# A change to a kernel

A Trainium2 kernel in Tile for eight cores. Each change is traced through the code before it is run; then its result is given, and at the end why.

## The inputs

From the reference program:

~~~python
kernel_name = 'mk_xattn_ffn_d1_seqx_r4_d72ffb'
~~~

The reference program's inputs, by name, type and shape, before any split over the cores:

~~~text
x: bfloat16 [8, 112, 512]
ctx_2048: bfloat16 [8, 375, 512]
L0_xattn_q_w: bfloat16 [512, 512]
L0_xattn_q_b: bfloat16 [512]
L0_xattn_k_w: bfloat16 [512, 512]
L0_xattn_k_b: bfloat16 [512]
L0_xattn_v_w: bfloat16 [512, 512]
L0_xattn_v_b: bfloat16 [512]
L0_xattn_k_img_w: bfloat16 [512, 512]
L0_xattn_k_img_b: bfloat16 [512]
L0_xattn_v_img_w: bfloat16 [512, 512]
L0_xattn_v_img_b: bfloat16 [512]
L0_xattn_o_w: bfloat16 [512, 512]
L0_xattn_o_b: bfloat16 [512]
L0_xattn_norm_q_w: bfloat16 [512]
L0_xattn_norm_k_w: bfloat16 [512]
L0_xattn_norm_k_img_w: bfloat16 [512]
L0_ffn_W1: bfloat16 [8, 512, 1024]
L0_ffn_b1: bfloat16 [8, 1024]
L0_ffn_W2: bfloat16 [8, 1024, 1024]
L0_ffn_b2: bfloat16 [8, 1024]
L0_ffn_W3: bfloat16 [8, 1024, 512]
L0_ffn_b3: bfloat16 [8, 512]
L0_ffn_Wg: bfloat16 [512, 8]
L0_ffn_bg: bfloat16 [8]
~~~

## The kernel

This version passes the check below.

~~~python
import contextlib
from concourse import mybir
import concourse.bass as bass
from concourse.masks import make_identity, make_upper_triangular
G = [list(range(8))]
AF = mybir.ActivationFunctionType
ALU = mybir.AluOpType
BF = mybir.dt.bfloat16
F32 = mybir.dt.float32
F16 = mybir.dt.float16
I32 = mybir.dt.int32
NOSYNC = mybir.DependencyInfo(mybir.DependencyClass.NoSync, mybir.DependencyReason.DATA)
L, D, H, NE = 112, 512, 1024, 8
T = 375
NIMG = 257
TT = [(0, 128), (128, 128), (256, 119)]
SHIFT = 1024.0
MARK = 4096.0
CAP = 32
MAIN = 8 * CAP
OVS = [32, 64, 128]
WX = ["q", "k_img", "k", "v_img", "v"]
def input_shard_spec():
    s = ("core_a", "core_b", "hbm")
    spec = {"x": (s, None, None), "ctx_2048": (s, None, None)}
    for n, d in (("W1", 3), ("b1", 2), ("W2", 3), ("b2", 2), ("W3", 3)):
        spec["L0_ffn_" + n] = (s,) + (None,) * (d - 1)
    for n in WX:
        spec["L0_xattn_%s_w" % n] = (s, None)
    return spec
def kernel(tc, ins, outs):
    nc = tc.nc
    A = {k[len("L0_xattn_"):]: v for k, v in ins.items() if k.startswith("L0_xattn_")}
    Fp = {k[len("L0_ffn_"):]: v for k, v in ins.items() if k.startswith("L0_ffn_")}
    with tc.sbuf_pool(name="sb", bufs=1) as sb, tc.sbuf_pool(name="wk", bufs=3) as wk, \
            tc.psum_pool(name="ps", bufs=8) as pp:
        wt = {nm: sb.tile([128, 8, 4, 64], BF, name="wt_" + nm) for nm in WX[:3]}
        wtv = sb.tile([128, 8, 2, 4, 64], BF, name="wtv")
        xg = [sb.tile([L, 8, 256], BF, name="xg%d" % i) for i in range(2)]
        mall = sb.tile([L, 8, NE], BF, name="mall")
        mallr = sb.tile([L, 8, NE], BF, name="mallr")
        goty = [sb.tile([128, D], BF, name="goty%d" % k) for k in range(2)]
        goto = sb.tile([128, OVS[-1] // 16, D], BF, name="goto")
        res = [sb.tile([L, 8, 256], BF, name="res%d" % i) for i in range(2)]
        lands = [wt[nm][:] for nm in WX[:3]] + [wtv[:], mall[:], mallr[:], goto[:]] \
            + [t[:] for p in (xg, res, goty) for t in p]
        with tc.collective(replica_groups=G, shared_outs=lands, sems=15) as cc:
            body(nc, tc, cc, ins, outs, A, Fp, sb, wk, pp, wt, wtv, xg, mall, mallr, goty, goto, res)
def body(nc, tc, cc, ins, outs, A, Fp, sb, wk, pp, wt, wtv, xg, mall, mallr, goty, goto, res):
    sems = list(cc.sems)
    gota = [wt[nm][0:L].rearrange("p r c o -> p r (c o)") for nm in ("q", "k_img")]
    xgr = res
    def bank(dt=F32):
        return pp.tile([128, 512 if dt == F32 else 1024], dt, name="bank", tag="bank")
    def send(dst, src, sem, **kw):
        return cc.remote_dma_broadcast_einops(dst, src, remote_sem=sem, **kw)
    AG = dict(repeat="R p f -> S p R f")
    A2A = dict(rearrange="R p S f -> S p R f")
    nc.scalar.preload_act_table_set("natural_log_exp_and_others")
    own = sb.tile([128, 3, D], BF, name="own")
    xb = sb.tile([L + 1, D], BF, name="xb")
    x = xb[0:L]
    ctx = sb.tile([128, 3, D], BF, name="ctx")
    cd = ins["ctx_2048"][0]
    def load_own(q, i):
        q.dma_start(out=own[64 * (i % 2):64 * (i % 2) + 64, i // 2, :], in_=A[WX[i] + "_w"][:, :])
    load_own(nc.sync, 0)
    load_own(nc.scalar, 1)
    nc.sync.dma_start(out=x, in_=ins["x"][0])
    load_own(nc.scalar, 2)
    nc.scalar.dma_start(out=ctx[:, 0:2, :], in_=cd[0:256].rearrange("(a p) c -> p a c", p=128))
    nc.sync.dma_start(out=ctx[0:119, 2, :], in_=cd[256:375])
    qrow = sb.tile([4, 128], BF, name="qrow")
    groups = [[("kib", A["k_img_b"], 4), ("nki", A["norm_k_img_w"], 4), ("nq", A["norm_q_w"], 4),
               ("kb", A["k_b"], 4), ("nk", A["norm_k_w"], 4)],
              [("vb", A["v_b"], 4), ("vib", A["v_img_b"], 4), ("ob", A["o_b"], 4),
               ("b1", Fp["b1"][0], 8), ("b2", Fp["b2"][0], 8)]]
    ident = sb.tile([128, 128], BF, name="ident")
    make_identity(nc, ident[:])
    iot = sb.tile([L, 128], F16, name="iot")
    pick = sb.tile([4, 4, L], BF, name="pick")
    nc.gpsimd.memset(pick[:], 1.0)
    nc.gpsimd.affine_select(out=pick[:], in_=pick[:], compare_op=ALU.is_equal, fill=0.0, base=0,
                            pattern=[[-1, 4], [0, L]], channel_multiplier=1)
    early = nc.gpsimd.iota(iot[:], [[1, 128]], base=-int(SHIFT), channel_multiplier=0,
                           allow_small_or_imprecise_dtypes=True)
    rows, R = [], {}
    with tc.issue_after(early.ins):
        nc.gpsimd.dma_start(out=qrow[:], in_=A["q_b"].rearrange("(a p) -> a p", p=128))
    for g, items in enumerate(groups):
        t = sb.tile([sum(n for _, _, n in items), 128], BF, name="rows%d" % g)
        r0 = 0
        for i, (nm, ap, n) in enumerate(items):
            with tc.issue_after(early.ins):
                (nc.sync if g or i > 2 else nc.gpsimd).dma_start(out=t[r0:r0 + n, :], in_=ap.rearrange("(a p) -> a p", p=128))
            R[nm] = (g, r0)
            r0 += n
        rows.append(t)
        if g == 0:
            load_own(nc.sync, 3)
            load_own(nc.sync, 4)
    wo = sb.tile([128, 4, D], BF, name="wo")
    nc.sync.dma_start(out=wo[:], in_=A["o_w"].rearrange("(a p) c -> p a c", p=128))
    wg = sb.tile([128, 4, NE], BF, name="wg")
    nc.sync.dma_start(out=wg[:], in_=Fp["Wg"].rearrange("(a p) n -> p a n", p=128))
    nc.sync.dma_start(out=xb[L:L + 1, :], in_=A["o_b"].rearrange("(a p) -> a p", a=1))
    bgrow = sb.tile([1, NE], BF, name="bgrow")
    nc.sync.dma_start(out=bgrow[:], in_=Fp["bg"].rearrange("(a p) -> a p", a=1))
    b3 = sb.tile([NE, D], BF, name="b3")
    nc.sync.dma_start(out=b3[:], in_=Fp["b3"][:, :])
    ones = sb.tile([128, 512], BF, name="ones")
    nc.vector.memset(ones[:], 1.0)
    inv512 = sb.tile([128, 128], BF, name="inv512")
    nc.vector.memset(inv512[:], 1.0 / 512)
    inv16 = sb.tile([128, 1], BF, name="inv16")
    nc.vector.memset(inv16[:], 1.0 / 16)
    epsq = sb.tile([128, 1], F32, name="epsq")
    nc.vector.memset(epsq[:], 1e-6)
    epsk = sb.tile([128, 1], F32, name="epsk")
    nc.vector.memset(epsk[:], 32e-6)
    epsl = sb.tile([128, 1], F32, name="epsl")
    nc.vector.memset(epsl[:], 1e-5)
    def fill(n, after=None):
        warm = bank()
        with tc.issue_after(after.ins) if after is not None else contextlib.nullcontext():
            for _ in range(n):
                last = nc.tensor.matmul(warm[:], ones[:, 0:128], ones[:], start=True, stop=True)
        return last
    fill(5)
    def rsqrt(out, in_, eps, n):
        t = wk.tile([128, L], F32, name="lnv")
        tt = t[0:n, 0:in_.shape[1]]
        nc.scalar.activation(tt, in_, AF.Ln, bias=eps[0:n])
        nc.scalar.activation(out, tt, AF.Exp, scale=-0.5)
    U = sb.tile([128, 128], BF, name="U")
    make_upper_triangular(nc, U[:], 1.0, diag=False)
    na = len(OVS) + 2
    thr = sb.tile([1, na - 1], F32, name="thr")
    for k, n in enumerate(OVS + [896]):
        nc.vector.memset(thr[:, k:k + 1], float(n))
    def layernorm(xin, xout):
        st = wk.tile([L, 6], F32, name="bnst")
        mv = wk.tile([L, 2], F32, name="bnmv")
        nc.vector.bn_stats(st[:], xin)
        nc.vector.bn_aggr(mv[:], st[:])
        rs = wk.tile([L, 1], F32, name="bnrs")
        with tc.issue_after(snt[1].ins):
            rsqrt(rs[:], mv[:, 1:2], epsl, L)
        nc.vector.tensor_scalar(xout, xin, mv[:, 0:1], rs[:], ALU.subtract, ALU.mult)
    snd = sb.tile([128, 6, 4, 64], BF, name="snd")
    snt = []
    incs = []
    def turn(i, after):
        r0 = 64 * (i % 2)
        pb = bank(BF)
        with tc.issue_after(after.ins) if after is not None else contextlib.nullcontext():
            for c in range(4):
                tr = nc.tensor.transpose(pb[:, c * 64:(c + 1) * 64], own[r0:r0 + 64, i // 2, c * 128:(c + 1) * 128],
                                         ident[r0:r0 + 64, r0:r0 + 64])
        snt.append((nc.scalar.copy if i in (0, 1, 3) else nc.vector.tensor_copy)(
            snd[:, i], pb[:, 0:256].rearrange("p (c o) -> p c o", c=4)))
        return tr
    def send_weights(i):
        t = wt[WX[i]] if i < 3 else wtv
        src = snd[:, i].rearrange("p c o -> p (c o)") if i < 3 else snd[:, 3:5].rearrange("p w c o -> p (w c o)")
        dst = t[:].rearrange("p r c o -> p r (c o)") if i < 3 else t[:].rearrange("p r w c o -> p r (w c o)")
        incs.append(send(dst, src, sems[i], **AG))
    tr = None
    for i in range(3):
        tr = fill(1, turn(i, tr))
        send_weights(i)
    def project(dst, nm, o, rhs, first=True, last=True):
        for c in range(4):
            for j in range(2):
                nc.tensor.matmul(dst[64 * j:64 * j + 64], wt[nm][:, 2 * o + j, c, :], rhs[:, c, :],
                                 start=(first and c == 0), stop=(last and c == 3))
    xn = sb.tile([L, D], BF, name="xn")
    layernorm(x, xn[:])
    pb = bank(BF)
    for c in range(4):
        nc.tensor.transpose(pb[:, c * 128:c * 128 + L], xn[:, c * 128:(c + 1) * 128], ident[0:L, 0:L])
    xnT = sb.tile([128, 4, L], BF, name="xnT")
    nc.vector.tensor_copy(xnT[:], pb[:, 0:512].rearrange("p (c l) -> p c l", c=4)[:, :, 0:L])
    ctxT = sb.tile([128, 4, 384], BF, name="ctxT")
    for i, (t0, n) in enumerate(TT):
        pb = bank(BF)
        for c in range(4):
            nc.tensor.transpose(pb[:, c * 128:c * 128 + n], ctx[0:n, i, c * 128:(c + 1) * 128], ident[0:n, 0:n])
        nc.vector.tensor_copy(ctxT[:, :, t0:t0 + n], pb[:, 0:512].rearrange("p (c l) -> p c l", c=4)[:, :, 0:n])
    pb = bank(BF)
    for c in range(4):
        tr = nc.tensor.transpose(pb[:, c * 128:c * 128 + L], x[:, c * 128:(c + 1) * 128], ident[0:L, 0:L])
    for i in (3, 4):
        tr = turn(i, tr)
    send_weights(3)
    for i, t in enumerate([wt[nm] for nm in WX[:3]] + [wtv]):
        cc.wait_inc(sems[i], incs[i], acquire=[t[:]])
    weights_sent = cc.last_trigger
    fill(2, tr)
    ctxT2 = sb.tile([128, 4, 119], BF, name="ctxT2")
    nc.gpsimd.memset(ctxT2[:, :, 0:1], 0.0)
    nc.gpsimd.tensor_copy(ctxT2[:, :, 1:119], ctxT[:, :, 257:375])
    xT = sb.tile([128, 4, L], BF, name="xT")
    nc.scalar.copy(xT[:], pb[:, 0:512].rearrange("p (c l) -> p c l", c=4)[:, :, 0:L])
    w1 = sb.tile([128, 4, H], BF, name="w1")
    w2 = sb.tile([128, 8, H], BF, name="w2")
    w3 = sb.tile([128, 8, D], BF, name="w3")
    with tc.issue_after(weights_sent.ins):
        nc.gpsimd.dma_start(out=w1[:], in_=Fp["W1"][0].rearrange("(a p) c -> p a c", p=128))
        nc.gpsimd.dma_start(out=w2[:], in_=Fp["W2"][0].rearrange("(a p) c -> p a c", p=128))
        w3d = nc.gpsimd.dma_start(out=w3[:], in_=Fp["W3"][0].rearrange("(a p) c -> p a c", p=128))
    identb = sb.tile([L + 1, L], BF, name="identb")
    with tc.issue_after(w3d.ins):
        nc.gpsimd.memset(identb[:], 1.0)
        nc.gpsimd.affine_select(out=identb[:], in_=identb[:], compare_op=ALU.is_equal, fill=0.0, base=0,
                                pattern=[[-1, L]], channel_multiplier=1)
        nc.gpsimd.affine_select(out=identb[:], in_=identb[:], compare_op=ALU.is_gt, fill=1.0, base=L,
                                pattern=[[0, L]], channel_multiplier=-1)
    cols = [None, None]
    def make_cols(g):
        n = rows[g].shape[0]
        pb = bank(BF)
        nc.tensor.transpose(pb[:, 0:n], rows[g][:], ident[0:n, 0:n])
        cols[g] = sb.tile([128, n], F32, name="cols%d" % g)
        nc.vector.tensor_copy(cols[g][:], pb[:, 0:n])
        return pb
    def col(nm, o, n=1):
        g, r = R[nm]
        return cols[g][:, r + o:r + o + n]
    pq = bank()
    nc.tensor.matmul(pq[:, 0:4 * L], qrow[:], pick[:].rearrange("k o l -> k (o l)"), start=True, stop=False)
    for o in range(4):
        project(pq[:, o * L:(o + 1) * L], "q", o, xnT, first=False, last=(o == 3))
    make_cols(0)
    kbn = sb.tile([128, 4], F32, name="kbn")
    nc.vector.tensor_tensor(kbn[:], col("kib", 0, 4), col("nki", 0, 4), ALU.mult)
    sqq = sb.tile([128, 4, L], BF, name="sqq")
    nc.scalar.activation(sqq[:], pq[:, 0:4 * L], AF.Square)
    kT = sb.tile([128, 4, 384], BF, name="kT")
    sqk = sb.tile([128, 4, 384], BF, name="sqk")
    nc.gpsimd.memset(sqk[:, :, T:384], 1.0)
    pks = [bank() for _ in range(4)]
    rk = sb.tile([128, 3], F32, name="rk")
    PT = sb.tile([128, 3, 4, 4, L], BF, name="PT")
    def finish_q():
        pss = bank()
        for o in range(4):
            nc.tensor.matmul(pss[:, 0:L], inv512[:], sqq[:, o, :], start=(o == 0), stop=(o == 3))
        rq = sb.tile([128, L], F32, name="rq")
        rsqrt(rq[:], pss[:, 0:L], epsq, 128)
        for o in range(4):
            nc.vector.scalar_tensor_tensor(qT[:, o, :], pq[:, o * L:(o + 1) * L], col("nq", o), rq[:], ALU.mult, ALU.mult)
    qT = sb.tile([128, 4, L], BF, name="qT")
    def project_k(nm, bn, nn, a, b, inner=None):
        for o in range(4):
            pk = pks[o]
            project(pk[:, a:b], nm, o, ctxT[:, :, a:b])
            if o == 0 and inner is not None:
                inner()
            if a == 0:
                nc.scalar.activation(sqk[:, o, a:b], pk[:, a:b], AF.Square, bias=col(bn, o))
                if o % 2:
                    nc.scalar.activation(kT[:, o, a:b], pk[:, a:b], AF.Identity, scale=col(nn, o), bias=kbn[:, o:o + 1])
                else:
                    done = nc.vector.tensor_scalar(kT[:, o, a:b], pk[:, a:b], col(bn, o), col(nn, o), ALU.add, ALU.mult)
            else:
                kb = wk.tile([128, T - NIMG], F32, name="kb")
                nc.vector.tensor_scalar(kb[:], pk[:, a:b], col(bn, o), None, ALU.add)
                done = nc.vector.tensor_scalar(kT[:, o, a:b], kb[:], col(nn, o), None, ALU.mult)
                nc.gpsimd.tensor_tensor(sqk[:, o, a:b], kb[:], kb[:], ALU.mult)
        return done
    def key_scale(i0, i1):
        psk = bank()
        for i in range(i0, i1):
            for o in range(4):
                nc.tensor.matmul(psk[:, i:i + 1], sqk[:, o, i * 128:(i + 1) * 128], inv16[:], start=(o == 0), stop=(o == 3))
        rsqrt(rk[:, i0:i1], psk[:, i0:i1], epsk, 128)
    def scores(i):
        t0, n = TT[i]
        bk = [bank() for _ in range(4)]
        for o in range(4):
            for j in range(4):
                nc.tensor.matmul(bk[j][0:n, o * L:(o + 1) * L], kT[32 * j:32 * j + 32, o, t0:t0 + n],
                                 qT[32 * j:32 * j + 32, o, :], start=True, stop=True)
        for j in range(4):
            nc.scalar.activation(PT[0:n, i, j], bk[j][0:n, 0:4 * L], AF.Exp, scale=rk[0:n, i:i + 1])
    project_k("k_img", "kib", "nki", 0, NIMG, finish_q)
    key_scale(0, 2)
    scores(0)
    k_done = project_k("k", "kb", "nk", NIMG, T)
    key_scale(2, 3)
    scores(1)
    below = sb.tile([L, 8, 8], F16, name="below")
    nc.gpsimd.iota(below[:], [[-1, 8], [1, 8]], base=0, channel_multiplier=0, allow_small_or_imprecise_dtypes=True)
    lower = sb.tile([L, 1, 8], F32, name="lower")
    with tc.issue_after(k_done.ins):
        pid = nc.vector.partition_id()
        nc.vector.tensor_scalar(lower[:], below[:, bass.ds(pid, 1), :], 0.0, None, ALU.is_lt)
    pb = make_cols(1)
    obc = sb.tile([128, 4], BF, name="obc")
    nc.vector.tensor_copy(obc[:], pb[:, R["ob"][1]:R["ob"][1] + 4])
    vsum = sb.tile([128, 4], F32, name="vsum")
    nc.vector.tensor_tensor(vsum[:], col("vb", 0, 4), col("vib", 0, 4), ALU.add)
    V = sb.tile([128, 2, 16, 33], BF, name="V")
    nc.gpsimd.memset(V[:, :, :, 32:33], 1.0)
    V2 = sb.tile([128, 16, 66], BF, name="V2")
    nc.gpsimd.memset(V2[:, :, 32:33], 1.0)
    nc.gpsimd.memset(V2[:, :, 33:66], 0.0)
    nc.gpsimd.memset(V2[0:1, :, 65:66], 1.0)
    nc.gpsimd.memset(V2[0:1, :, 32:33], 0.0)
    for i in range(2):
        pv = bank()
        for c in range(4):
            nc.tensor.matmul(pv[:], ctxT[:, c, i * 128:(i + 1) * 128], wtv[:, :, 0, c, :],
                             start=(c == 0), stop=(c == 3))
        nc.vector.tensor_copy(V[:, i, :, 0:32], pv[:].rearrange("p (h d) -> p h d", d=32))
    scores(2)
    pv = bank()
    for c in range(4):
        nc.tensor.matmul(pv[0:1, :], ctxT[:, c, 256:257], wtv[:, :, 0, c, :], start=(c == 0), stop=(c == 3))
    nc.vector.tensor_copy(V2[0:1, :, 33:65], pv[0:1, :].rearrange("p (h d) -> p h d", d=32))
    pv = bank()
    for c in range(4):
        nc.tensor.matmul(pv[0:119, :], ctxT2[:, c, :], wtv[:, :, 1, c, :], start=(c == 0), stop=(c == 3))
    nc.vector.tensor_copy(V2[0:119, :, 0:32], pv[0:119, :].rearrange("p (h d) -> p h d", d=32))
    wto = sb.tile([128, 4, D], BF, name="wto")
    for hf in range(2):
        pb = bank(BF)
        for c in range(2):
            for o in range(4):
                k = hf * 2 + c
                nc.tensor.transpose(pb[:, c * 512 + o * 128:c * 512 + (o + 1) * 128], wo[:, o, k * 128:(k + 1) * 128],
                                    ident[:])
        nc.scalar.copy(wto[:, hf * 2:hf * 2 + 2, :], pb[:])
    def gate_base(pr):
        for c in range(4):
            nc.tensor.matmul(pr[0:L, 0:NE], xT[:, c, :], wg[:, c, :], start=(c == 0), stop=False)
            last = nc.tensor.matmul(pr[0:L, 0:NE], obc[:, c:c + 1].broadcast_to([128, L]), wg[:, c, :], start=False, stop=False)
        return last
    def residual(po):
        for hf in range(2):
            cs = slice(hf * 256, hf * 256 + 256)
            nc.tensor.matmul(po[hf][0:L, 0:256], identb[:], xb[:, cs], start=True, stop=False)
    attnT = sb.tile([128, 2, L], BF, name="attnT")
    attnT2 = sb.tile([128, 2, L], BF, name="attnT2")
    rz = sb.tile([L, 4, 8], F32, name="rz")
    bad = sb.tile([L, 1], F32, name="bad")
    x1 = sb.tile([L, D], F32, name="x1")
    xn2 = [sb.tile([L, 256], BF, name="xn2%d" % i) for i in range(2)]
    msk = sb.tile([L, NE], BF, name="msk")
    comb = sb.tile([L, NE], BF, name="comb")
    combT = sb.tile([NE, L], BF, name="combT")
    ats = []
    for o in range(4):
        pa = bank()
        for j in range(4):
            h = 4 * o + j
            c0 = j * 66
            nc.tensor.matmul(pa[0:L, c0:c0 + 66], PT[0:119, 2, j, o, :], V2[0:119, h, :], start=True, stop=False)
            for i in range(2):
                pvl = nc.tensor.matmul(pa[0:L, c0 + 33:c0 + 66], PT[:, i, j, o, :], V[:, i, h, :],
                                       start=False, stop=(i == 1))
        if o < 3:
            fill(1, pvl)
        pav = pa[0:L, 0:264].rearrange("p (g d) -> p g d", d=33)
        with tc.issue_after(norm.ins) if o else contextlib.nullcontext():
            nc.vector.reciprocal(rz[:, o, :], pav[:, :, 32])
        at = wk.tile([L, 2, 4, 32], BF, name="at", bufs=4)
        norm = nc.vector.tensor_tensor(at[:].rearrange("p k j d -> p j k d"),
                                pav[:, :, 0:32].rearrange("p (j k) d -> p j k d", k=2),
                                rz[:, o, :].rearrange("p (j k) -> p j k", k=2).unsqueeze(3).broadcast_to([L, 4, 2, 32]),
                                ALU.mult)
        ats.append(at)
    po = [bank() for _ in range(2)]
    with tc.issue_after(pvl.ins):
        residual(po)
    pg = bank()
    with tc.issue_after(pvl.ins):
        for c in range(4):
            for o in range(4):
                nc.tensor.matmul(pg[:, c * NE:(c + 1) * NE], wo[:, o, c * 128:(c + 1) * 128], wg[:, o, :],
                                 start=(o == 0), stop=(o == 3))
        for c in range(4):
            nc.tensor.matmul(pg[0:L, 32:40], ones[:, 0:L], wg[:, c, :], start=(c == 0), stop=(c == 3))
        nc.tensor.matmul(pg[0:L, 40:48], ones[0:1, 0:L], bgrow[:], start=True, stop=True)
    whl = sb.tile([128, 2, 4 * NE], BF, name="whl")
    csbg = sb.tile([L, 16], F32, name="csbg")
    with tc.issue_after(norm.ins):
        nc.vector.tensor_copy(whl[:, 0, :], pg[:, 0:32])
        nc.vector.tensor_tensor(whl[:, 1, :], pg[:, 0:32], whl[:, 0, :], ALU.subtract)
        nc.vector.tensor_scalar(csbg[:, 0:8], pg[0:L, 32:40], -1.0, None, ALU.mult)
        nc.vector.tensor_copy(csbg[:, 8:16], pg[0:L, 40:48])
    def after_attention(po, bad, mall, xg, sm):
        pbs = [bank() for _ in range(2)]
        for o in range(4):
            pb = pbs[o // 2]
            for k in range(2):
                tr = nc.tensor.matmul(pb[:, (o % 2) * 128:(o % 2) * 128 + L], ats[o][:, k].rearrange("p j d -> p (j d)"),
                                 ident[0:L, 0:L], start=(k == 0), stop=(k == 1))
        for o in range(2):
            nc.scalar.activation(attnT[:, o, :], pbs[0][:, o * 128:o * 128 + L], AF.Identity, bias=vsum[:, o:o + 1])
        nc.vector.tensor_tensor(attnT2[:], pbs[1][:, 0:256].rearrange("p (o l) -> p o l", o=2)[:, :, 0:L],
                                vsum[:, 2:4].unsqueeze(2).broadcast_to([128, 2, L]), ALU.add)
        pr = bank()
        with tc.issue_after(tr.ins):
            tr = gate_base(pr)
        def aT(c):
            return attnT[:, c, :] if c < 2 else attnT2[:, c - 2, :]
        st = wk.tile([L, 2, 6], F32, name="bnst2")
        for hf in range(2):
            cs = slice(hf * 256, hf * 256 + 256)
            with tc.issue_after(tr.ins):
                for c in range(4):
                    last = nc.tensor.matmul(po[hf][0:L, 0:256], aT(c), wto[:, c, cs], start=False, stop=(c == 3))
            nc.vector.bn_stats(st[:, hf, :], po[hf][0:L, 0:256])
        with tc.issue_after(last.ins):
            for c in range(4):
                for k in range(2):
                    last = nc.tensor.matmul(pr[0:L, 0:NE], aT(c), whl[:, k, c * NE:(c + 1) * NE], start=False,
                                            stop=(c == 3 and k == 1))
        fill(7, last)
        mv = wk.tile([L, 2], F32, name="bnmv")
        nc.vector.bn_aggr(mv[:], st[:].rearrange("p a b -> p (a b)"))
        rs = wk.tile([L, 1], F32, name="bnrs")
        rsqrt(rs[:], mv[:, 1:2], epsl, L)
        lg = wk.tile([L, NE], F32, name="lg")
        nc.vector.scalar_tensor_tensor(lg[:], csbg[:, 0:8], mv[:, 0:1], pr[0:L, 0:NE], ALU.mult, ALU.add)
        nmr = wk.tile([L, 1], F32, name="nmr")
        nm = nc.vector.scalar_tensor_tensor(nmr[:], mv[:, 0:1], -1.0, rs[:], ALU.mult, ALU.mult)
        with tc.issue_after(nm.ins):
            nc.vector.scalar_tensor_tensor(lg[:], lg[:], rs[:], csbg[:, 8:16], ALU.mult, ALU.add)
        mx = wk.tile([L, 8], F32, name="mx")
        nc.vector.max(mx[:], lg[:])
        ms = nc.vector.tensor_scalar(msk[:], lg[:], mx[:, 1:2], bad[:] if bad is not None else None, ALU.is_ge,
                                *([ALU.add] if bad is not None else []))
        nc.scalar.activation(xn2[0][:], po[0][0:L, 0:256], AF.Identity, scale=rs[:], bias=nmr[:])
        with tc.issue_after(ms.ins):
            nc.vector.tensor_scalar(xn2[1][:], po[1][0:L, 0:256], mv[:, 0:1], rs[:], ALU.subtract, ALU.mult)
        inc = [send(mall[:], msk[:], sems[sm], **AG)]
        inc += [send(xg[i][:], xn2[i][:], sems[sm + 1 + i], **AG) for i in range(2)]
        for hf in range(2):
            nc.scalar.copy(x1[:, hf * 256:hf * 256 + 256], po[hf][0:L, 0:256])
        cc.wait_inc(sems[sm], inc[0], acquire=[mall[:]])
        for i in range(2):
            cc.wait_inc(sems[sm + 1 + i], inc[1 + i], acquire=[xg[i][:]])
        return lg, mx
    def gate_weights(lg, mx, after):
        nmx = wk.tile([L, 1], F32, name="nmx")
        nc.vector.tensor_scalar(nmx[:], mx[:, 0:1], -1.0, None, ALU.mult)
        eg = wk.tile([L, NE], F32, name="eg")
        zg = wk.tile([L, 1], F32, name="zg")
        gexp = nc.scalar.activation(eg[:], lg[:], AF.Exp, bias=nmx[:], accum_out=zg[:])
        gl = nc.scalar.preload_act_table_set("gelu_and_others")
        tc.add_manual_dep(gl.ins, gexp.ins.name, NOSYNC, reason="table order")
        with tc.issue_after(after.ins) if after is not None else contextlib.nullcontext():
            rzg = wk.tile([L, 1], F32, name="rzg")
            nc.vector.reciprocal(rzg[:], zg[:])
            mk = wk.tile([L, NE], F32, name="mk")
            nc.vector.tensor_scalar(mk[:], lg[:], mx[:, 1:2], rzg[:], ALU.is_ge, ALU.mult)
            nc.vector.tensor_tensor(comb[:], mk[:], eg[:], ALU.mult)
    ok = wk.tile([L, 32], F32, name="ok")
    rzf = rz[:].rearrange("p o g -> p (o g)")
    nc.vector.tensor_scalar(ok[:], rzf, 1e-30, None, ALU.is_gt)
    nc.vector.scalar_tensor_tensor(ok[:], rzf, 1e20, ok[:], ALU.is_lt, ALU.mult)
    nc.vector.tensor_reduce(bad[:], ok[:], mybir.AxisListType.X, ALU.min)
    nc.vector.tensor_scalar(bad[:], bad[:], 0.5, MARK, ALU.is_lt, ALU.mult)
    lg, mx = after_attention(po, bad, mall, xg, 4)
    pn = bank()
    mallf = mall[:].rearrange("p s e -> p (s e)")
    nc.tensor.matmul(pn[0:L, 64:128], ones[0:L, 0:L], mallf, start=True, stop=True)
    rk_mm = nc.tensor.matmul(pn[0:L, 0:64], U[0:L, 0:L], mallf, start=True, stop=True)
    fill(3, rk_mm)
    rank = pn[0:L, 0:64].rearrange("p (s e) -> p s e", s=8)
    ov = sb.tile([L, 8, NE], F32, name="ov")
    nc.vector.tensor_scalar(ov[:], pn[0:L, 64:128].rearrange("p (s e) -> p s e", s=8), float(CAP), 0.0,
                            ALU.subtract, ALU.max)
    me = bass.ds(pid, 1)
    m = mall[:, :, me]
    rm = sb.tile([L, 8, 1], F32, name="rm")
    nc.vector.scalar_tensor_tensor(rm[:], m, -SHIFT, rank[:, :, me], ALU.mult, ALU.add)
    tot = sb.tile([1, NE], F32, name="tot")
    nc.vector.tensor_reduce(tot[:], ov[0:1].rearrange("p s e -> p e s"), mybir.AxisListType.X, ALU.add)
    mxt = sb.tile([1, 8], F32, name="mxt")
    nc.vector.max(mxt[:], tot[:])
    ge = sb.tile([1, na - 1], F32, name="ge")
    seli = sb.tile([1, 1], I32, name="seli")
    with nc.allow_low_precision("small integers"):
        nc.vector.tensor_scalar(ge[:], thr[:], mxt[:, 0:1], 0.0, ALU.is_lt, ALU.add, accum_out=seli[:])
    S = sb.tile([L, 2, 8, 16], BF, name="S")
    nc.vector.tensor_tensor(S[:], iot[:, 0:32].rearrange("p (k j) -> p k j", k=2).unsqueeze(2).broadcast_to([L, 2, 8, 16]),
                            rm[:, :, 0].unsqueeze(1).unsqueeze(3).broadcast_to([L, 2, 8, 16]), ALU.is_equal)
    part = sb.tile([L, 2, 8, 256], BF, name="part")
    xs = sb.tile([128, 4, 448], BF, name="xs")
    def xgc(xg, s, c):
        return xg[c // 2][:, s, (c % 2) * 128:(c % 2) * 128 + 128]
    def overflow_slot(out, rank, member, offset, n):
        mo = wk.tile([L, n], F32, name="mo")
        nc.vector.scalar_tensor_tensor(mo[:], rank, CAP - SHIFT, member, ALU.is_ge, ALU.mult)
        nc.vector.tensor_scalar(mo[:], mo[:], -4.0 * SHIFT, 4.0 * SHIFT - CAP, ALU.mult, ALU.add)
        nc.vector.tensor_tensor(out, rank, offset, ALU.add)
        nc.vector.tensor_tensor(out, out, mo[:], ALU.add)
    of = sb.tile([L, 9], F32, name="of")
    nc.vector.memset(of[:, 0:1], 0.0)
    nc.vector.tensor_tensor_scan(of[:, 1:9], ov[:, :, me][:, :, 0], ov[:, :, me][:, :, 0], 0.0, ALU.add, ALU.bypass)
    po2 = sb.tile([L, 8], F32, name="po2")
    overflow_slot(po2[:], rm[:, :, 0], m[:, :, 0], of[:, 0:8], 8)
    def overflow_matrix(OV):
        So = wk.tile([L, 8, 128], BF, name="So", bufs=1)
        so = nc.vector.tensor_tensor(So[:, :, 0:OV], iot[:, 0:OV].unsqueeze(1).broadcast_to([L, 8, OV]),
                                po2[:].unsqueeze(2).broadcast_to([L, 8, OV]), ALU.is_equal)
        return So, so
    So, so = overflow_matrix(OVS[0])
    gate_weights(lg, mx, so)
    N0 = MAIN + OVS[0]
    for c0 in range(0, 4, 2):
        ps = [bank() for _ in range(2)]
        with tc.issue_after(gat.ins) if c0 else contextlib.nullcontext():
            for c in range(2):
                pk = ps[c][:, 0:MAIN].rearrange("p (k s j) -> p k s j", k=2, s=8)
                for s in range(8):
                    gat = nc.tensor.matmul(pk[:, :, s, :], xgc(xg, s, c0 + c), S[:, :, s, :], start=True, stop=True)
        if c0 == 0:
            gat = fill(1, gat)
        with tc.issue_after(gat.ins):
            for c in range(2):
                for s in range(8):
                    gat = nc.tensor.matmul(ps[c][:, MAIN:N0], xgc(xg, s, c0 + c), So[:, s, 0:OVS[0]],
                                           start=(s == 0), stop=(s == 7))
                (nc.vector.tensor_copy if c % 2 else nc.scalar.copy)(xs[:, c0 + c, 0:N0], ps[c][:, 0:N0])
    h1 = sb.tile([128, 8, 448], BF, name="h1")
    PRE = 3
    ps = [bank() for _ in range(PRE)]
    for c0 in range(0, 4, 2):
        for o in range(PRE):
            with tc.issue_after(gat.ins):
                for c in range(c0, c0 + 2):
                    gat = nc.tensor.matmul(ps[o][:, 0:N0], w1[:, c, o * 128:(o + 1) * 128], xs[:, c, 0:N0],
                                           start=(c == 0), stop=(c == 3))
    for o in range(PRE):
        nc.scalar.activation(h1[:, o, 0:N0], ps[o][:, 0:N0], AF.Gelu, bias=col("b1", o))
    sel = nc.values_load(seli[0:1, 0:1], min_val=0, max_val=na - 1,
                         skip_runtime_bounds_check_because="a sum of na - 1 comparisons")
    def mlp(NS, between=None, later=None, done=0):
        for o in range(done, 8):
            p = bank()
            for c in range(4):
                nc.tensor.matmul(p[:, 0:NS], w1[:, c, o * 128:(o + 1) * 128], xs[:, c, 0:NS],
                                 start=(c == 0), stop=(c == 3))
            nc.scalar.activation(h1[:, o, 0:NS], p[:, 0:NS], AF.Gelu, bias=col("b1", o))
        if between is not None:
            between()
        h2 = wk.tile([128, 8, 448], BF, name="h2", bufs=1)
        for o in range(8):
            p = bank()
            for c in range(8):
                nc.tensor.matmul(p[:, 0:NS], w2[:, c, o * 128:(o + 1) * 128], h1[:, c, 0:NS],
                                 start=(c == 0), stop=(c == 7))
            nc.scalar.activation(h2[:, o, 0:NS], p[:, 0:NS], AF.Gelu, bias=col("b2", o))
            if o == 0 and later is not None:
                later()
        return h2
    def comb_rows():
        pb = bank(BF)
        nc.tensor.transpose(pb[0:NE, 0:L], comb[:], ident[0:L, 0:L])
        nc.vector.tensor_copy(combT[:], pb[0:NE, 0:L])
    def begin_sum():
        pf = [bank() for _ in range(2)]
        for i in range(2):
            nc.tensor.matmul(pf[i][0:L, 0:256], combT[:], b3[:, i * 256:(i + 1) * 256], start=True, stop=False)
        return pf
    fin = [sb.tile([L, 256], BF, name="fin%d" % i) for i in range(2)]
    od = outs[0].rearrange("b l d -> l b d")
    def finish_half(i, pf):
        nc.vector.tensor_tensor(fin[i][:], pf[0:L, 0:256], x1[:, i * 256:(i + 1) * 256], ALU.add)
        incr = send(res[i][:], fin[i][:], sems[9 + i], **AG)
        cc.wait_inc(sems[9 + i], incr, acquire=[res[i][:]])
        (nc.sync if i else nc.scalar).dma_start(out=od[:, :, i * 256:(i + 1) * 256], in_=res[i][:])
    def arm_fixed(OV):
        cc.rebase()
        NS, nk = MAIN + OV, OV // 16
        if OV != OVS[0]:
            So, _ = overflow_matrix(OV)
            p = bank()
            for c in range(4):
                for s in range(8):
                    nc.tensor.matmul(p[:, c * OV:(c + 1) * OV], xgc(xg, s, c), So[:, s, 0:OV],
                                     start=(s == 0), stop=(s == 7))
            nc.vector.tensor_copy(xs[:, :, MAIN:NS], p[:, 0:4 * OV].rearrange("p (c n) -> p c n", c=4))
        pn2 = bank()
        nc.tensor.matmul(pn2[0:L, 0:NE], U[0:L, 0:L], msk[:], start=True, stop=True)
        rmo = wk.tile([L, NE], F32, name="rmo")
        nc.vector.scalar_tensor_tensor(rmo[:], msk[:], -SHIFT, pn2[0:L, 0:NE], ALU.mult, ALU.add)
        Sw = wk.tile([L, 10, 8, 16], BF, name="Sw", bufs=1)
        def weighted(out, nk, pos):
            sh = [L, nk, 8, 16]
            nc.vector.tensor_tensor(
                out, iot[:, 0:nk * 16].rearrange("p (k j) -> p k j", k=nk).unsqueeze(2).broadcast_to(sh),
                pos.unsqueeze(1).unsqueeze(3).broadcast_to(sh), ALU.is_equal)
            nc.vector.tensor_tensor(out, out, comb[:].unsqueeze(1).unsqueeze(3).broadcast_to(sh), ALU.mult)
        weighted(Sw[:, 0:2], 2, rmo[:])
        lo = wk.tile([L, 8, NE], F32, name="lo")
        nc.vector.tensor_tensor(lo[:], ov[:], lower[:, 0, :].unsqueeze(2).broadcast_to([L, 8, NE]), ALU.mult)
        oo = wk.tile([L, NE], F32, name="oo")
        nc.vector.tensor_reduce(oo[:], lo[:].rearrange("p s e -> p e s"), mybir.AxisListType.X, ALU.add)
        poo = wk.tile([L, NE], F32, name="poo")
        overflow_slot(poo[:], rmo[:], msk[:], oo[:], NE)
        weighted(Sw[:, 2:2 + nk], nk, poo[:])
        ST = wk.tile([128, 10, L], BF, name="ST", bufs=1)
        pf = []
        def between():
            comb_rows()
            for k0 in range(0, 2 + nk, 8):
                n = min(8, 2 + nk - k0)
                pb = bank(BF)
                for k in range(n):
                    nc.tensor.transpose(pb[:, k * 128:k * 128 + L], Sw[:, k0 + k].rearrange("p e j -> p (e j)"),
                                        ident[0:L, 0:L])
                nc.vector.tensor_copy(ST[:, k0:k0 + n], pb[:, 0:n * 128].rearrange("p (k l) -> p k l", k=n)[:, :, 0:L])
        h2 = mlp(NS, between, lambda: pf.extend(begin_sum()), PRE if OV == OVS[0] else 0)
        kd = 2 if nk == 2 else 1
        groups = [(kk, d) for kk in range(nk) for d in range(kd)]
        yo = part[0:16].rearrange("p h s f -> p (h s f)").rearrange("p (k f) -> p k f", f=D)
        for k0 in range(0, len(groups), 4):
            ps = [bank() for _ in range(2)]
            for c in range(8 // kd):
                for g in range(4):
                    kk, d = groups[k0 + g]
                    a = MAIN + kk * 16
                    c_ = c + d * (8 // kd)
                    nc.tensor.matmul(ps[g // 2][32 * g:32 * g + 16, :], h2[:, c_, a:a + 16], w3[:, c_, :],
                                     start=(c == 0), stop=(c == 8 // kd - 1))
            for g in range(4):
                (nc.scalar.copy if g // 2 else nc.vector.tensor_copy)(yo[:, k0 + g, :], ps[g // 2][32 * g:32 * g + 16, :])
        ng = len(groups)
        inco = send(goto[:, 0:ng, :], yo[:, 0:ng, :], sems[7], repeat="R p k f -> S (R p) k f")
        incy = []
        for i in range(2):
            y = wk.tile([128, 2, 256], BF, name="y%d" % i, bufs=1)
            cs = slice(i * 256, i * 256 + 256)
            for k in range(2):
                p = bank()
                for c in range(8):
                    nc.tensor.matmul(p[:, 0:256], h2[:, c, k * 128:(k + 1) * 128], w3[:, c, cs], start=(c == 0), stop=(c == 7))
                (nc.scalar.copy if k else nc.vector.tensor_copy)(y[:, k, :], p[:, 0:256])
            incy.append(send(goty[i][:].rearrange("p (k f) -> p k f", k=2), y[:], sems[8 + 6 * i],
                             rearrange="R (S p) k f -> S (R p) k f"))
        cc.wait_inc(sems[7], inco, acquire=[goto[:, 0:ng, :]])
        for i in range(2):
            for k in range(ng):
                nc.tensor.matmul(pf[i][0:L, 0:256], ST[:, 2 + groups[k][0], :], goto[:, k, i * 256:(i + 1) * 256],
                                 start=False, stop=False)
            cc.wait_inc(sems[8 + 6 * i], incy[i], acquire=[goty[i][:]])
            for k in range(2):
                nc.tensor.matmul(pf[i][0:L, 0:256], ST[:, k, :], goty[i][:, k * 256:(k + 1) * 256],
                                 start=False, stop=(k == 1))
            finish_half(i, pf[i])
    def arm_any(mall, xg):
        pn = bank()
        mallf = mall[:].rearrange("p s e -> p (s e)")
        nc.tensor.matmul(pn[0:L, 64:128], ones[0:L, 0:L], mallf, start=True, stop=True)
        nc.tensor.matmul(pn[0:L, 0:64], U[0:L, 0:L], mallf, start=True, stop=True)
        nall = wk.tile([L, 8, 1], F32, name="nall", bufs=1)
        nc.vector.tensor_copy(nall[:], pn[0:L, 64:128].rearrange("p (s e) -> p s e", s=8)[:, :, me])
        pos = wk.tile([L, 8, 1], F32, name="pos", bufs=1)
        nc.vector.scalar_tensor_tensor(pos[:], mall[:, :, me], -SHIFT,
                                       pn[0:L, 0:64].rearrange("p (s e) -> p s e", s=8)[:, :, me], ALU.mult, ALU.add)
        offs = wk.tile([L, 9], F32, name="offs", bufs=1)
        nc.vector.memset(offs[:, 0:1], 0.0)
        nc.vector.tensor_tensor_scan(offs[:, 1:9], nall[:, :, 0], nall[:, :, 0], 0.0, ALU.add, ALU.bypass)
        nc.vector.tensor_tensor(pos[:, :, 0], pos[:, :, 0], offs[:, 0:8], ALU.add)
        NS = 448
        for r in range(2):
            iob = wk.tile([L, NS], F16, name="iob", bufs=1)
            nc.gpsimd.iota(iob[:], [[1, NS]], base=r * NS - int(SHIFT), channel_multiplier=0,
                           allow_small_or_imprecise_dtypes=True)
            Sb = wk.tile([L, 8, NS], BF, name="Sb", bufs=1)
            for s in range(8):
                nc.vector.tensor_scalar(Sb[:, s, :], iob[:], pos[:, s, :], None, ALU.is_equal)
            for c in range(4):
                p = bank()
                for s in range(8):
                    nc.tensor.matmul(p[:, 0:NS], xgc(xg, s, c), Sb[:, s, :], start=(s == 0), stop=(s == 7))
                nc.vector.tensor_copy(xs[:, c, 0:NS], p[:, 0:NS])
            h2 = mlp(NS)
            yb = wk.tile([128, 4, D], BF, name="yb", bufs=1)
            for k in range(4):
                mm = min(128, NS - k * 128)
                p = bank()
                for c in range(8):
                    nc.tensor.matmul(p[0:mm, :], h2[:, c, k * 128:k * 128 + mm], w3[:, c, :], start=(c == 0), stop=(c == 7))
                nc.scalar.copy(yb[0:mm, k, :], p[0:mm, :])
            for s in range(8):
                pb = bank(BF)
                for k in range(4):
                    mm = min(128, NS - k * 128)
                    nc.tensor.transpose(pb[0:mm, k * 128:k * 128 + L], Sb[:, s, k * 128:k * 128 + mm], ident[0:L, 0:L])
                STb = wk.tile([128, 4, L], BF, name="STb", bufs=2)
                nc.vector.tensor_copy(STb[0:64], pb[0:64, 0:512].rearrange("p (k l) -> p k l", k=4)[:, :, 0:L])
                nc.vector.tensor_copy(STb[64:128, 0:3], pb[64:128, 0:384].rearrange("p (k l) -> p k l", k=3)[:, :, 0:L])
                p = bank()
                for k in range(4):
                    mm = min(128, NS - k * 128)
                    nc.tensor.matmul(p[0:L, :], STb[0:mm, k, :], yb[0:mm, k, :], start=(k == 0), stop=(k == 3))
                for hf in range(2):
                    pc = p[0:L, hf * 256:hf * 256 + 256]
                    if r == 0:
                        nc.vector.tensor_copy(part[:, hf, s, :], pc)
                    else:
                        nc.vector.tensor_tensor(part[:, hf, s, :], pc, part[:, hf, s, :], ALU.add)
        inc = [send(gota[i], part[:, i], sems[7 + i], **A2A) for i in range(2)]
        comb_rows()
        pf = begin_sum()
        diag = wk.tile([L, L], BF, name="diag", bufs=2)
        for i in range(2):
            cc.wait_inc(sems[7 + i], inc[i], acquire=[gota[i]])
        cf = wk.tile([L, NE], F32, name="cf", bufs=1)
        nc.vector.tensor_copy(cf[:], comb[:])
        for e in range(8):
            diag = wk.tile([L, L], BF, name="diag", bufs=2)
            nc.vector.tensor_scalar(diag[:], ident[0:L, 0:L], cf[:, e:e + 1], None, ALU.mult)
            for i in range(2):
                nc.tensor.matmul(pf[i][0:L, 0:256], diag[:], gota[i][:, e, :], start=False, stop=(e == 7))
        for i in range(2):
            finish_half(i, pf[i])
    def attention_true_max():
        rkb = wk.tile([128, 384], F32, name="rkb", bufs=1)
        pk = bank()
        for o in range(4):
            nc.tensor.matmul(pk[:, 0:384], inv16[:].broadcast_to([128, 128]), sqk[:, o, :], start=(o == 0), stop=(o == 3))
        nc.scalar.activation(rkb[:], pk[:, 0:384], AF.Ln, bias=epsk[:])
        nc.scalar.activation(rkb[:], rkb[:], AF.Exp, scale=-0.5)
        kn = wk.tile([128, 4, 384], BF, name="kn", bufs=1)
        for o in range(4):
            nc.vector.tensor_tensor(kn[:, o, 0:T], kT[:, o, 0:T], rkb[:, 0:T], ALU.mult)
        for o in range(4):
            for j in range(4):
                h = 4 * o + j
                p = bank()
                nc.tensor.matmul(p[0:L, 0:T], qT[32 * j:32 * j + 32, o, :], kn[32 * j:32 * j + 32, o, 0:T],
                                 start=True, stop=True)
                P = wk.tile([L, 384], BF, name="P", bufs=2)
                for a, b in ((0, NIMG), (NIMG, T)):
                    hm = wk.tile([L, 1], F32, name="hm")
                    nc.vector.tensor_reduce(hm[:], p[0:L, a:b], mybir.AxisListType.X, ALU.max, negate=True)
                    hz = wk.tile([L, 1], F32, name="hz")
                    nc.scalar.activation(P[:, a:b], p[0:L, a:b], AF.Exp, bias=hm[:], accum_out=hz[:])
                    nc.vector.reciprocal(hz[:], hz[:])
                    nc.vector.tensor_scalar(P[:, a:b], P[:, a:b], hz[:], None, ALU.mult)
                pb = bank(BF)
                for i, (t0, n) in enumerate(TT):
                    nc.tensor.transpose(pb[0:n, i * 128:i * 128 + L], P[:, t0:t0 + n], ident[0:L, 0:L])
                Pt = wk.tile([128, 3, L], BF, name="Pt", bufs=2)
                for i, (t0, n) in enumerate(TT):
                    nc.vector.tensor_copy(Pt[0:n, i, :], pb[0:n, i * 128:i * 128 + L])
                p = bank()
                for i in range(2):
                    nc.tensor.matmul(p[0:L, 0:32], Pt[:, i, :], V[:, i, h, 0:32], start=(i == 0), stop=False)
                nc.tensor.matmul(p[0:L, 0:32], Pt[0:119, 2, :], V2[0:119, h, 33:65], start=False, stop=True)
                nc.tensor.matmul(p[0:L, 32:64], Pt[0:119, 2, :], V2[0:119, h, 0:32], start=True, stop=True)
                nc.vector.tensor_copy(ats[o][:, :, j, :], p[0:L, 0:64].rearrange("p (k d) -> p k d", k=2))
    for arm in tc.Switch(sel, na):
        if arm < len(OVS):
            arm_fixed(OVS[arm])
        elif arm == len(OVS):
            arm_any(mall, xg)
        else:
            attention_true_max()
            po = [bank() for _ in range(2)]
            residual(po)
            gate_weights(*after_attention(po, None, mallr, xgr, 11), None)
            arm_any(mallr, xgr)
~~~

## The check

Each version is built for the chip and then run in the instruction-level simulator with its race detector on. The run must end, and the outputs must be finite and agree with the reference within bounds. A version can fail by a data race, a semaphore race, a deadlock, NaN or inf, wrong values, a read of memory that it has not written, or a refusal by the build. The simulator fills memory that was never written with NaN and refuses most reads of bytes that still belong to an earlier tile. Tile gives a tile its slot at its first write; tiles of one tag take their slots in the order in which the code first writes them, while other ready work may be reordered; a deadlock over slots is found when the kernel is built. The race detector takes semaphore waits and drains, with what follows from them, as order. Queue order serves between TensorE's matmuls and transposes, except in the row-tile case below; on another engine it does not order a compute instruction's write after an earlier compute instruction's read, whatever the distance. It also counts as data races, when nothing orders them, two engines on one PSUM bank and 32-partition quadrant, reads included; two matmuls from different row tiles of one tiling mode into one bank and quadrant; and two Pool instructions in which different Q7 cores both read or both write the same 16 partitions, the cores being counted from each operand's start partition. A wait on an engine's compute instruction covers its earlier compute instructions. Most reads of SBUF or PSUM bytes last written under another tensor's name are refused, padding included.

## Change 1, to the kernel above

~~~diff
--- before.py
+++ after.py
@@ -70,9 +70,13 @@
     load_own(nc.scalar, 2)
     nc.scalar.dma_start(out=ctx[:, 0:2, :], in_=cd[0:256].rearrange("(a p) c -> p a c", p=128))
     nc.sync.dma_start(out=ctx[0:119, 2, :], in_=cd[256:375])
+    load_own(nc.sync, 3)
+    load_own(nc.sync, 4)
+    rows = [sb.tile([n, 128], BF, name="rows%d" % g) for g, n in enumerate((12, 8, 28))]
+    nc.sync.dma_start(out=rows[0][0:4, :], in_=A["norm_q_w"].rearrange("(a p) -> a p", p=128))
     qrow = sb.tile([4, 128], BF, name="qrow")
-    groups = [[("kib", A["k_img_b"], 4), ("nki", A["norm_k_img_w"], 4), ("nq", A["norm_q_w"], 4),
-               ("kb", A["k_b"], 4), ("nk", A["norm_k_w"], 4)],
+    groups = [[("nq", None, 4), ("kib", A["k_img_b"], 4), ("nki", A["norm_k_img_w"], 4)],
+              [("kb", A["k_b"], 4), ("nk", A["norm_k_w"], 4)],
               [("vb", A["v_b"], 4), ("vib", A["v_img_b"], 4), ("ob", A["o_b"], 4),
                ("b1", Fp["b1"][0], 8), ("b2", Fp["b2"][0], 8)]]
     ident = sb.tile([128, 128], BF, name="ident")
@@ -84,23 +88,18 @@
                             pattern=[[-1, 4], [0, L]], channel_multiplier=1)
     early = nc.gpsimd.iota(iot[:], [[1, 128]], base=-int(SHIFT), channel_multiplier=0,
                            allow_small_or_imprecise_dtypes=True)
-    rows, R = [], {}
+    R = {}
     with tc.issue_after(early.ins):
         nc.gpsimd.dma_start(out=qrow[:], in_=A["q_b"].rearrange("(a p) -> a p", p=128))
     for g, items in enumerate(groups):
-        t = sb.tile([sum(n for _, _, n in items), 128], BF, name="rows%d" % g)
         r0 = 0
-        for i, (nm, ap, n) in enumerate(items):
-            with tc.issue_after(early.ins):
-                (nc.sync if g or i > 2 else nc.gpsimd).dma_start(out=t[r0:r0 + n, :], in_=ap.rearrange("(a p) -> a p", p=128))
+        for nm, ap, n in items:
+            if ap is not None:
+                with tc.issue_after(early.ins):
+                    (nc.sync if g else nc.gpsimd).dma_start(out=rows[g][r0:r0 + n, :],
+                                                            in_=ap.rearrange("(a p) -> a p", p=128))
             R[nm] = (g, r0)
             r0 += n
-        rows.append(t)
-        if g == 0:
-            load_own(nc.sync, 3)
-            load_own(nc.sync, 4)
-    wo = sb.tile([128, 4, D], BF, name="wo")
-    nc.sync.dma_start(out=wo[:], in_=A["o_w"].rearrange("(a p) c -> p a c", p=128))
     wg = sb.tile([128, 4, NE], BF, name="wg")
     nc.sync.dma_start(out=wg[:], in_=Fp["Wg"].rearrange("(a p) n -> p a n", p=128))
     nc.sync.dma_start(out=xb[L:L + 1, :], in_=A["o_b"].rearrange("(a p) -> a p", a=1))
@@ -167,13 +166,14 @@
         incs.append(send(dst, src, sems[i], **AG))
     tr = None
     for i in range(3):
-        tr = fill(1, turn(i, tr))
+        tr = fill(1 + i // 2, turn(i, tr))
         send_weights(i)
     def project(dst, nm, o, rhs, first=True, last=True):
         for c in range(4):
             for j in range(2):
-                nc.tensor.matmul(dst[64 * j:64 * j + 64], wt[nm][:, 2 * o + j, c, :], rhs[:, c, :],
-                                 start=(first and c == 0), stop=(last and c == 3))
+                mm = nc.tensor.matmul(dst[64 * j:64 * j + 64], wt[nm][:, 2 * o + j, c, :], rhs[:, c, :],
+                                      start=(first and c == 0), stop=(last and c == 3))
+        return mm
     xn = sb.tile([L, D], BF, name="xn")
     layernorm(x, xn[:])
     pb = bank(BF)
@@ -187,25 +187,36 @@
         for c in range(4):
             nc.tensor.transpose(pb[:, c * 128:c * 128 + n], ctx[0:n, i, c * 128:(c + 1) * 128], ident[0:n, 0:n])
         nc.vector.tensor_copy(ctxT[:, :, t0:t0 + n], pb[:, 0:512].rearrange("p (c l) -> p c l", c=4)[:, :, 0:n])
-    pb = bank(BF)
-    for c in range(4):
-        tr = nc.tensor.transpose(pb[:, c * 128:c * 128 + L], x[:, c * 128:(c + 1) * 128], ident[0:L, 0:L])
-    for i in (3, 4):
-        tr = turn(i, tr)
-    send_weights(3)
-    for i, t in enumerate([wt[nm] for nm in WX[:3]] + [wtv]):
-        cc.wait_inc(sems[i], incs[i], acquire=[t[:]])
-    weights_sent = cc.last_trigger
-    fill(2, tr)
+    tr = turn(3, tr)
     ctxT2 = sb.tile([128, 4, 119], BF, name="ctxT2")
     nc.gpsimd.memset(ctxT2[:, :, 0:1], 0.0)
     nc.gpsimd.tensor_copy(ctxT2[:, :, 1:119], ctxT[:, :, 257:375])
-    xT = sb.tile([128, 4, L], BF, name="xT")
-    nc.scalar.copy(xT[:], pb[:, 0:512].rearrange("p (c l) -> p c l", c=4)[:, :, 0:L])
+    cols = [None, None, None]
+    def make_cols(g, pb, c0=0):
+        n = rows[g].shape[0]
+        nc.tensor.transpose(pb[:, c0:c0 + n], rows[g][:], ident[0:n, 0:n])
+        cols[g] = sb.tile([128, n], F32, name="cols%d" % g)
+        nc.vector.tensor_copy(cols[g][:], pb[:, c0:c0 + n])
+        return pb
+    def col(nm, o, n=1):
+        g, r = R[nm]
+        return cols[g][:, r + o:r + o + n]
+    for i in range(3):
+        cc.wait_inc(sems[i], incs[i], acquire=[wt[WX[i]][:]])
+    pq = bank()
+    qmm = nc.tensor.matmul(pq[:, 0:4 * L], qrow[:], pick[:].rearrange("k o l -> k (o l)"), start=True, stop=False)
+    for o in range(4):
+        qmm = project(pq[:, o * L:(o + 1) * L], "q", o, xnT, first=False, last=(o == 3))
+    tr = turn(4, qmm)
+    send_weights(3)
+    weights_sent = cc.last_trigger
+    cc.wait_inc(sems[3], incs[3], acquire=[wtv[:]])
     w1 = sb.tile([128, 4, H], BF, name="w1")
     w2 = sb.tile([128, 8, H], BF, name="w2")
     w3 = sb.tile([128, 8, D], BF, name="w3")
+    wo = sb.tile([128, 4, D], BF, name="wo")
     with tc.issue_after(weights_sent.ins):
+        nc.gpsimd.dma_start(out=wo[:], in_=A["o_w"].rearrange("(a p) c -> p a c", p=128))
         nc.gpsimd.dma_start(out=w1[:], in_=Fp["W1"][0].rearrange("(a p) c -> p a c", p=128))
         nc.gpsimd.dma_start(out=w2[:], in_=Fp["W2"][0].rearrange("(a p) c -> p a c", p=128))
         w3d = nc.gpsimd.dma_start(out=w3[:], in_=Fp["W3"][0].rearrange("(a p) c -> p a c", p=128))
@@ -216,22 +227,8 @@
                                 pattern=[[-1, L]], channel_multiplier=1)
         nc.gpsimd.affine_select(out=identb[:], in_=identb[:], compare_op=ALU.is_gt, fill=1.0, base=L,
                                 pattern=[[0, L]], channel_multiplier=-1)
-    cols = [None, None]
-    def make_cols(g):
-        n = rows[g].shape[0]
-        pb = bank(BF)
-        nc.tensor.transpose(pb[:, 0:n], rows[g][:], ident[0:n, 0:n])
-        cols[g] = sb.tile([128, n], F32, name="cols%d" % g)
-        nc.vector.tensor_copy(cols[g][:], pb[:, 0:n])
-        return pb
-    def col(nm, o, n=1):
-        g, r = R[nm]
-        return cols[g][:, r + o:r + o + n]
-    pq = bank()
-    nc.tensor.matmul(pq[:, 0:4 * L], qrow[:], pick[:].rearrange("k o l -> k (o l)"), start=True, stop=False)
-    for o in range(4):
-        project(pq[:, o * L:(o + 1) * L], "q", o, xnT, first=False, last=(o == 3))
-    make_cols(0)
+    with tc.issue_after(tr.ins):
+        pbc = make_cols(0, bank(BF))
     kbn = sb.tile([128, 4], F32, name="kbn")
     nc.vector.tensor_tensor(kbn[:], col("kib", 0, 4), col("nki", 0, 4), ALU.mult)
     sqq = sb.tile([128, 4, L], BF, name="sqq")
@@ -285,6 +282,7 @@
         for j in range(4):
             nc.scalar.activation(PT[0:n, i, j], bk[j][0:n, 0:4 * L], AF.Exp, scale=rk[0:n, i:i + 1])
     project_k("k_img", "kib", "nki", 0, NIMG, finish_q)
+    make_cols(1, pbc, 16)
     key_scale(0, 2)
     scores(0)
     k_done = project_k("k", "kb", "nk", NIMG, T)
@@ -296,7 +294,12 @@
     with tc.issue_after(k_done.ins):
         pid = nc.vector.partition_id()
         nc.vector.tensor_scalar(lower[:], below[:, bass.ds(pid, 1), :], 0.0, None, ALU.is_lt)
-    pb = make_cols(1)
+    pb = bank(BF)
+    for c in range(4):
+        tr = nc.tensor.transpose(pb[:, c * 128:c * 128 + L], x[:, c * 128:(c + 1) * 128], ident[0:L, 0:L])
+    xT = sb.tile([128, 4, L], BF, name="xT")
+    nc.scalar.copy(xT[:], pb[:, 0:512].rearrange("p (c l) -> p c l", c=4)[:, :, 0:L])
+    pb = make_cols(2, bank(BF))
     obc = sb.tile([128, 4], BF, name="obc")
     nc.vector.tensor_copy(obc[:], pb[:, R["ob"][1]:R["ob"][1] + 4])
     vsum = sb.tile([128, 4], F32, name="vsum")
~~~

### Trace

1. Hunks in order.
   - H1: `load_own(nc.sync, 3)` and `load_own(nc.sync, 4)` move up. `rows` becomes three tiles of 12, 8 and 28 rows. `norm_q_w` loads early into `rows[0][0:4]`. The groups are reordered.
   - H2: the row loop fills the existing tiles. The `wo` tile and load leave the sync queue.
   - H3: `fill(1 + i // 2, ...)`; `project` returns its last matmul.
   - H4: the x transposes, `turn(4)`, `send_weights(3)`, four waits and `fill(2, tr)` are removed or moved. `turn(3)` stays, the Q projection comes earlier, `turn(4, qmm)` follows it, and `wo` loads on gpsimd.
   - H5: the old `make_cols`, `col` and `pq` block is removed; `pbc = make_cols(0, bank(BF))` is added.
   - H6: `make_cols(1, pbc, 16)` after the first `project_k`.
   - H7: x transposes, `xT` and `make_cols(2, bank(BF))`.

2. Row tiles and the index map. Group 0 gives nq=(0,0), kib=(0,4), nki=(0,8), with `rows[0]` of 12 rows. Rows 0:4 come from the sync load outside the loop, since `ap is not None` skips nq inside it. Rows 4:8 and 8:12 come from gpsimd. Group 1 gives kb=(1,0), nk=(1,4): 8 rows. Group 2 gives vb 0, vib 4, ob 8, b1 12, b2 20, ending at 28. All rows of all three tiles are written under their own names, so the transposes of `rows[g][:]` read no unwritten byte.

3. Who needs which columns, and when? `kbn` reads kib and nki from `cols[0]`. `finish_q` reads nq from `cols[0]`. The first `project_k` uses kib and nki. The second uses kb and nk, from `cols[1]`, which `make_cols(1, pbc, 16)` creates after the first `project_k` and before the second. `vsum`, b1 and b2 use `cols[2]`, made before `vsum`. `col` looks up `cols[g]` at call time, and no call precedes its tile.

4. `own` loads. Index 3 writes partitions 64:128 of slice 1, and index 4 writes partitions 0:64 of slice 2. Indices 0, 1 and 2 write (0:64, 0), (64:128, 0) and (0:64, 1). These are disjoint, and `turn(3)` and `turn(4)` read exactly what was loaded, with `ident[64:128,64:128]` and `ident[0:64,0:64]` respectively.

5. `snd` and send 3. `send_weights(3)` reads `snd[:, 3:5]`. Slice 3 comes from `turn(3)` by a scalar copy, slice 4 from `turn(4)` by a vector copy. Both are traced before the send, so tile dependencies order it. `incs[3]` is appended there, before `cc.wait_inc(sems[3], incs[3], ...)`.

6. Can the cores lock, since send 3 now follows waits? The chain on one core is: waits on sems 0 to 2, Q projection, `turn(4)`, send 3. Each core issues sends 0 to 2 without depending on any remote data: `turn(0..2)` read only `own` and `ident`. Every peer's increments for sems 0 to 2 therefore arrive. Send 3 then goes out from each core, and wait 3 follows it. No cycle exists in that chain. Each semaphore still has its one send and one wait; none is shared by the move.

7. `weights_sent = cc.last_trigger` is taken right after `send_weights(3)`, so it is send 3's trigger. The `wo`, `w1`, `w2` and `w3` loads hang behind it on gpsimd. Do any of those feed send 3 or its predecessors? `wo` is first read by the `wto` transposes, much later, and `w1` to `w3` later still. No back edge appears. `wo` is one full tile from one DMA, so its readers have a writer.

8. The Q projection. `pq[:, 0:448]` is opened by the K=4 matmul with `start=True`, and all later matmuls use `first=False`. The bits are set over 448 columns in all four quadrants, so they accumulate. At o=0 the outputs are partitions 0:64 and 64:128, columns 0:112; at o=3, columns 336:448, last c=3 with stop. That is unchanged arithmetic. `qmm` is the instruction returned for o=3, c=3, j=1, so `turn(4, qmm)` gets a real TensorE instruction.

9. Slots of tag `bank`, 8 of them. First writes from there run: pb of `turn(3)`, `pq`, pb of `turn(4)`, `pbc`, `pks[0]`, `pss`, `pks[1..3]`, `psk`, four `bk`. `pbc` is now kept until `make_cols(1)`. At `pks[3]` the live set is at most `pq`, the `turn(4)` bank, `pbc`, `pks` (4) and `pss`: 8 in all. The `turn(4)` bank is freed by its vector copy, and `pq` by `qT`.
   Then `scores(0)` needs four banks beside the four `pks`, which are read until the second `project_k`. That is exactly 8, so `psk` and `pbc` must be free. `psk` frees on its `rsqrt`. `pbc` frees on the copy in `make_cols(1)`.

10. Could the last release be stuck behind `bk`? `make_cols(1)` needs `rows[1]` (local DMA), `ident` and the earlier copy out of `pbc`. None of these needs a slot that `bk` holds. Even if `psk` is written first, `bk` merely takes slots later. The deadlock suspicion finds no cycle.

11. The shared bank. `make_cols(0)` transposes [12,128] into columns 0:12, and `make_cols(1)` [8,128] into columns 16:24. As bf16 these are bytes 0:24 and 32:48. Page "PSUM — Partial Sum Buffer" in the Trainium skill says a 2-byte transpose writes aligned 4-byte words in pairs; both starts are on a word boundary and both counts are even, so no neighbour is hit. The second transpose clears bits in the bank, and nothing accumulates there. The vector read of columns 0:12 against the second TensorE write is same-bank, within one tile, which Tile serializes. K=12 and K=8 both start at partition 0, one row tile.

12. Row tiles elsewhere. `turn(3)` sits at row 64 and `turn(4)` at row 0, each in its own bank, and each bank is read by a copy before release. The fill banks have no reader but are full 128-row matmuls, not another row tile of the 64-row mode. No pair of different row tiles of one mode shares a bank.

13. `xT` move. The transposes write columns c*128 to c*128+112, and the scalar copy reads `[:, :, 0:L]` only, so no gap is read. The first use is `gate_base`, later. `x` is `xb[0:L]`, whose row L was written separately. `obc` reads `pb[:, 8:12]` of the `make_cols(2)` bank, inside the 28 columns written.

14. `issue_after(tr.ins)` around `make_cols(0)`: `tr` is the last transpose of `turn(4)`, so the added edge lies on TensorE, from an earlier instruction to a later one. SBUF growth is one small `rows` tile and one small `cols` tile, which is small. The operands stay SBUF to PSUM through TensorE and PSUM to SBUF through VectorE or ScalarE, all legal.

15. Weighing: the names, writers, semaphores and slots all close. The riskiest new access is the second use of `pbc` at column 16. It is closed by the word-aligned range of `nc.tensor.transpose(pb[:, c0:c0 + n], ...)` and by the release after `make_cols(1, pbc, 16)`, before `scores(0)` needs the slot. How `wait_inc` is emitted is not printed; the data dependencies give no cycle. The forecast is a pass.

Verdict before the run: it passes the check (chance of passing: 86 in 100).

### Result

The version passed the check.

## Why change 1 passed

A near version failed with a data race:

~~~text
concourse.bass_interp.WorkerRaceCondition: Worker process crashed during simulation: 1 (exit code 1), 3 (exit code 1), 4 (exit code 1), 6 (exit code 1), 7 (exit code 1)
Worker 1 raised bass_rust.RaceCondition: Multi-core race on wt_q_103: prior op issued by core 0, current op issued by core 0 (detected on core 0)
READ(wt_q_103) without proper synchronization with prior op WRITE(wt_q_103) that updates collective_0_88 to 8, but this READ only waited on collective_0_88 >= 0.
[cut]
~~~

From that version to this one (the hunks that bear on the fault; 5 others are left out):

~~~diff
--- before.py
+++ after.py
@@ -188,25 +188,20 @@
             nc.tensor.transpose(pb[:, c * 128:c * 128 + n], ctx[0:n, i, c * 128:(c + 1) * 128], ident[0:n, 0:n])
         nc.vector.tensor_copy(ctxT[:, :, t0:t0 + n], pb[:, 0:512].rearrange("p (c l) -> p c l", c=4)[:, :, 0:n])
-    pb = bank(BF)
-    for c in range(4):
-        tr = nc.tensor.transpose(pb[:, c * 128:c * 128 + L], x[:, c * 128:(c + 1) * 128], ident[0:L, 0:L])
     tr = turn(3, tr)
-    fill(2, tr)
     ctxT2 = sb.tile([128, 4, 119], BF, name="ctxT2")
     nc.gpsimd.memset(ctxT2[:, :, 0:1], 0.0)
     nc.gpsimd.tensor_copy(ctxT2[:, :, 1:119], ctxT[:, :, 257:375])
-    xT = sb.tile([128, 4, L], BF, name="xT")
-    nc.scalar.copy(xT[:], pb[:, 0:512].rearrange("p (c l) -> p c l", c=4)[:, :, 0:L])
     cols = [None, None, None]
-    def make_cols(g):
+    def make_cols(g, pb, c0=0):
         n = rows[g].shape[0]
-        pb = bank(BF)
-        nc.tensor.transpose(pb[:, 0:n], rows[g][:], ident[0:n, 0:n])
+        nc.tensor.transpose(pb[:, c0:c0 + n], rows[g][:], ident[0:n, 0:n])
         cols[g] = sb.tile([128, n], F32, name="cols%d" % g)
-        nc.vector.tensor_copy(cols[g][:], pb[:, 0:n])
+        nc.vector.tensor_copy(cols[g][:], pb[:, c0:c0 + n])
         return pb
     def col(nm, o, n=1):
         g, r = R[nm]
         return cols[g][:, r + o:r + o + n]
+    for i in range(3):
+        cc.wait_inc(sems[i], incs[i], acquire=[wt[WX[i]][:]])
     pq = bank()
     qmm = nc.tensor.matmul(pq[:, 0:4 * L], qrow[:], pick[:].rearrange("k o l -> k (o l)"), start=True, stop=False)
@@ -215,7 +210,6 @@
     tr = turn(4, qmm)
     send_weights(3)
-    for i, t in enumerate([wt[nm] for nm in WX[:3]] + [wtv]):
-        cc.wait_inc(sems[i], incs[i], acquire=[t[:]])
     weights_sent = cc.last_trigger
+    cc.wait_inc(sems[3], incs[3], acquire=[wtv[:]])
     w1 = sb.tile([128, 4, H], BF, name="w1")
     w2 = sb.tile([128, 8, H], BF, name="w2")
~~~

The Q projection is where the near version broke: its 32 matmuls (4 × 4 × 2) read `wt["q"]`, which remote sends fill. `cc.wait_inc` is a declaration; this core's reads and writes of the acquired buffer wait for the count only if they come after it. The passing version writes `cc.wait_inc(sems[i], incs[i], acquire=[wt[WX[i]][:]])` for i = 0 to 2 before `pq = bank()` and the `project(..., "q", ...)` calls, so these reads wait on `sems[0]`.

The near version declared all four waits after `send_weights(3)`, and so after the Q projection. Its message fits: the read of `wt_q_103` "only waited on collective_0_88 >= 0", while the prior write updates that semaphore to 8. The message names the buffer but no instruction; the reader is likely the first Q matmul. The k_img and k projections came after the late loop there too, so their reads wait for their counts.

The kernel before the change had its loop ahead of `pq`, which protected it. The rule comes from the settled behaviour of `wait_inc` and the message, not from a skill page. Nothing was run on a chip.

The trace in hindsight. Step 6 decided most: sends 0 to 2 need no remote data, and it places the waits ahead of the Q projection, but it never asks whether that placement orders the reads of `wt["q"]`. Step 6 errs in "waits on sems 0 to 2, Q projection, turn(4), send 3": the declarations hold no engine, and only the Q reads wait, on `sems[0]` alone; the k_img and k counts do not gate send 3. Step 8 checks the projection's accumulation but not its acquire. The counts recheck: 8 banks in step 9, bytes 0:24 and 32:48 in step 11. Step 15 left the question open with "How `wait_inc` is emitted is not printed", and it named the second use of `pbc` as the riskiest access instead of the moved reads of `wt["q"]`; the pass settles the builder's slot doubt of steps 9 and 10.

To carry over. When a change moves reads of a remotely filled buffer ahead of other work, check that the `wait_inc` acquiring that buffer is written before its first read, since a later declaration leaves that read unordered.
